# A change to a kernel

A Trainium2 kernel in raw Bass for eight cores. Each change is traced through the code before it is run; then its result is given, and at the end why.

## The inputs

From the reference program:

~~~python
kernel_name = 'mk_sandwich_d1_jaxref_1024_83c07e'
def setup_inputs(seed: int = 0):
    np.random.seed(seed)
    _w = jnp.asarray
    def _L0_attn_setup():
        import jax, jax.numpy as jnp
        import numpy as np
        D_MODEL = 1024
        NUM_HEADS = 16
        WINDOW = 128
        DISP = WINDOW // 2
        SHIFTED = True
        NEG = -9000000000000000.0
        def _create_mask(w):
            m = np.ones((w, w), dtype=np.float32)
            m[:DISP, -DISP:] = 0.0
            m[-DISP:, :DISP] = 0.0
            return jnp.asarray(m)
        key = jax.random.key(seed)
        ks = jax.random.split(key, 5)
        b, s, d = (4, 8192, D_MODEL)
        sc = 1.0 / np.sqrt(d)
        return {'x': jax.random.normal(ks[0], (b, s, d), jnp.float32), 'w_qkv': jax.random.normal(ks[1], (d, 3 * d), jnp.float32) * sc, 'b_qkv': jax.random.normal(ks[2], (3 * d,), jnp.float32) * 0.02, 'w_o': jax.random.normal(ks[3], (d, d), jnp.float32) * sc, 'b_o': jax.random.normal(ks[4], (d,), jnp.float32) * 0.02}
    _L0_attn_in = _L0_attn_setup()
    def _L0_ffn_setup():
        import jax, jax.numpy as jnp
        import numpy as np
        B, S, D = (2, 2048, 1024)
        I = 512
        E = 16
        TOP_K = 2
        def _mlp(x, wg, wu, wd):
            return jnp.einsum('bsi,id->bsd', jax.nn.silu(x @ wg) * (x @ wu), wd)
        key = jax.random.key(seed)
        ks = jax.random.split(key, 10)
        sc_d = 1.0 / np.sqrt(D)
        sc_i = 1.0 / np.sqrt(I)
        return {'x': jax.random.normal(ks[0], (B, S, D), dtype=jnp.float32), 'gate_w': jax.random.normal(ks[1], (D, E), dtype=jnp.float32) * sc_d, 'gate_b': jnp.zeros((E,), dtype=jnp.float32), 'shared_wg': jax.random.normal(ks[2], (D, I), dtype=jnp.float32) * sc_d, 'shared_wu': jax.random.normal(ks[3], (D, I), dtype=jnp.float32) * sc_d, 'shared_wd': jax.random.normal(ks[4], (I, D), dtype=jnp.float32) * sc_i, 'experts_wg': jax.random.normal(ks[5], (E, D, I), dtype=jnp.float32) * sc_d, 'experts_wu': jax.random.normal(ks[6], (E, D, I), dtype=jnp.float32) * sc_d, 'experts_wd': jax.random.normal(ks[7], (E, I, D), dtype=jnp.float32) * sc_i}
    _L0_ffn_in = _L0_ffn_setup()
    _d = {
        "L0_attn_x": _L0_attn_in["x"],
        "L0_attn_w_qkv": _L0_attn_in["w_qkv"],
        "L0_attn_b_qkv": _L0_attn_in["b_qkv"],
        "L0_attn_w_o": _L0_attn_in["w_o"],
        "L0_attn_b_o": _L0_attn_in["b_o"],
        "L0_ffn_gate_w": _L0_ffn_in["gate_w"],
        "L0_ffn_gate_b": _L0_ffn_in["gate_b"],
        "L0_ffn_shared_wg": _L0_ffn_in["shared_wg"],
        "L0_ffn_shared_wu": _L0_ffn_in["shared_wu"],
        "L0_ffn_shared_wd": _L0_ffn_in["shared_wd"],
        "L0_ffn_experts_wg": _L0_ffn_in["experts_wg"],
        "L0_ffn_experts_wu": _L0_ffn_in["experts_wu"],
        "L0_ffn_experts_wd": _L0_ffn_in["experts_wd"],
    }
    _x0 = _d["L0_attn_x"]
    _d["L0_attn_x"] = jax.random.normal(jax.random.fold_in(jax.random.key(seed), 1), (8, 4096, 1024), dtype=_x0.dtype)
    del _x0
    return _d
~~~

## The kernel

This version passes the check below. Parts that the changes do not touch are left out, as marked.

~~~python
from contextlib import ExitStack
import numpy as np
import concourse.bass as bass
import concourse.mybir as mybir
F32 = mybir.dt.float32
HALF = mybir.dt.float16
I32 = mybir.dt.int32
U8 = mybir.dt.uint8
NPHALF = np.float16
AF = mybir.ActivationFunctionType
ALU = mybir.AluOpType
AX = mybir.AxisListType
D = 1024
NE = 16
DI = 512
NQ = 2
ST = 128 * NQ
NSEG = 2 * NQ
NSLOT = 4
NCH = 24
NX = 7
GB = 4
C_REV, C_THR, C_LOW, C_J, C_P = 0, 16, 48, 304, 384
NCF = 385
NJ = 80
NOH = 6
SH_SLOT = (NE + 1) % NSLOT
NYB = 5
def build(ntok):
    nc = bass.Bass("TRN2", target_bir_lowering=False)
    NT = ntok // 128
    NG = NT // NQ
    NTILE = 2 * NT + NE - 1
    NSTEP = NTILE - NSLOT + 1
    NSH = NT
    xh = nc.dram_tensor("x", [ntok, D], F32, kind="ExternalInput")
    wqkv = nc.dram_tensor("wqkv", [D, 3 * D], F32, kind="ExternalInput")
    wo = nc.dram_tensor("wo", [D, D], F32, kind="ExternalInput")
    gatew = nc.dram_tensor("gatew", [D, NE], F32, kind="ExternalInput")
    swg = nc.dram_tensor("swg", [D, DI], F32, kind="ExternalInput")
    swu = nc.dram_tensor("swu", [D, DI], F32, kind="ExternalInput")
    swd = nc.dram_tensor("swd", [DI, D], F32, kind="ExternalInput")
    ewg = nc.dram_tensor("ewg", [NE, D, DI], F32, kind="ExternalInput")
    ewu = nc.dram_tensor("ewu", [NE, D, DI], F32, kind="ExternalInput")
    ewd = nc.dram_tensor("ewd", [NE, DI, D], F32, kind="ExternalInput")
    bqk = nc.dram_tensor("bqk", [128, 16], F32, kind="ExternalInput")
    bvcol = nc.dram_tensor("bvcol", [128, 8], F32, kind="ExternalInput")
    borow = nc.dram_tensor("borow", [1, D], F32, kind="ExternalInput")
    gbrow = nc.dram_tensor("gbrow", [1, NE], F32, kind="ExternalInput")
    consth = nc.dram_tensor("consth", [128, 512], HALF, kind="ExternalInput")
    constf = nc.dram_tensor("constf", [128, NCF], F32, kind="ExternalInput")
    outh = nc.dram_tensor("out", [ntok, D], F32, kind="ExternalOutput")
    x2h = nc.dram_tensor("x2h", [ntok, D], F32)
    z2h = nc.dram_tensor("z2h", [ntok, D], HALF)
    yh = nc.dram_tensor("yh", [NTILE * 128, D], F32)
    scr = nc.dram_tensor("scr", [NE + 1, 128, NCH * 512], HALF)
# ... lines 57 to 61 left out
    def sb(name, shape, dt, stack=ctx):
        return stack.enter_context(nc.sbuf_tensor(name, shape, dt))
    def sem(name):
        return ctx.enter_context(nc.semaphore(name))
# ... lines 66 to 104 left out
    wqkv_sb = sb("wqkv_sb", [128, 8, 3 * D], HALF, ctx_a)
    wo_sb = sb("wo_sb", [128, 8, D], HALF, ctx_a)
    xr = sb("xr", [128, NX, D], F32, ctx_a)
    z1_tm = sb("z1_tm", [128, 2, D], HALF, ctx_a)
    z1_fm = sb("z1_fm", [128, 8, ST], HALF, ctx_a)
    qf = sb("qf", [128, 8, ST], HALF, ctx_a)
    kf = sb("kf", [128, 8, ST], HALF, ctx_a)
    vt = sb("vt", [128, NQ, D], HALF, ctx_a)
    of = sb("of", [128, 8, ST], HALF, ctx_a)
    ctx_f = ExitStack()
    bobf = sb("bobf", [128, D], F32, ctx_f)
# ... lines 116 to 118 left out
    psb = sb("psb", [128, 2, 512], HALF, ctx_a)
    pts = sb("pts", [128, 2, 512], HALF, ctx_a)
    bvm = sb("bvm", [128, 8, 128], HALF, ctx_a)
    bobs = sb("bobs", [128, D], HALF, ctx_a)
    esel = sb("esel", [128, 128], HALF, ctx_a)
    gatew_sb = sb("gatew_sb", [128, 8, NE], HALF, ctx_a)
    bqk_sb = sb("bqk_sb", [128, 16], F32, ctx_a)
# ... lines 126 to 168 left out
    psa = ctx.enter_context(nc.psum_tensor("PSA", [128, 8, 512], F32))
    PS = psa.ap()
    PSH = psa.ap().bitcast(HALF)
    s_cst = sem("s_cst")
    s_bias = sem("s_bias")
    s_wqkv = sem("s_wqkv")
    s_wo_ld = sem("s_wo_ld")
    s_gw = sem("s_gw")
    s_conv0 = sem("s_conv0")
    s_conv1 = sem("s_conv1")
    s_x = [sem(f"s_xld{i}") for i in range(NX)]
    s_x2st = [sem(f"s_x2st{i}") for i in range(4)]
    s_z2st = [sem("s_z2st0"), sem("s_z2st1")]
    s_w0 = [sem(f"s_w0_{i}") for i in range(NSLOT)]
    s_wl = [sem(f"s_wl{i}") for i in range(NSLOT)]
    s_zg = [sem(f"s_zg{i}") for i in range(4)]
    s_cvs = sem("s_cvs")
    s_shw = sem("s_shw")
    s_yst = [sem(f"s_yst{i}") for i in range(3)]
    s_y1 = [sem(f"s_y1_{i}") for i in range(NYB)]
    s_y2 = [sem(f"s_y2_{i}") for i in range(NYB)]
    s_x2l = [sem(f"s_x2l{i}") for i in range(3)]
    s_ost = [sem("s_ost0"), sem("s_ost1")]
    s_tr1 = sem("s_tr1")
    s_qk = sem("s_qk")
    s_v = sem("s_v")
    s_s = sem("s_s")
    s_pt = sem("s_pt")
    s_pv = sem("s_pv")
    s_wo = sem("s_wo")
    s_tr2 = sem("s_tr2")
    s_gate = sem("s_gate")
    s_bmm = sem("s_bmm")
    s_rank = sem("s_rank")
    s_ix = sem("s_ix")
    s_zt = sem("s_zt")
    s_up = sem("s_up")
    s_ht = sem("s_ht")
    s_dn0 = sem("s_dn0")
    s_dn = sem("s_dn")
    s_su = sem("s_su")
    s_sd = sem("s_sd")
    s_qkev = sem("s_qkev")
    s_exp = sem("s_exp")
    s_of = sem("s_of")
    s_ge = sem("s_ge")
    s_z1 = sem("s_z1")
    s_z1fm = sem("s_z1fm")
    s_vev = sem("s_vev")
    s_t2 = sem("s_t2")
    s_gl = sem("s_gl")
    s_z2 = sem("s_z2")
    s_yfm = sem("s_yfm")
    s_gs = sem("s_gs")
    s_ya = sem("s_ya")
# ... lines 224 to 227 left out
    s_bvm = sem("s_bvm")
    s_bob = sem("s_bob")
    s_sub = sem("s_sub")
    s_p = sem("s_p")
    s_ptev = sem("s_ptev")
    s_x2 = sem("s_x2")
    s_glb = sem("s_glb")
    s_cnt = sem("s_cnt")
# ... lines 236 to 250 left out
    def kpf(s):
        return s.rearrange("(k p) f -> p k f", p=128)
    def flat(t):
        return t.rearrange("p a b -> p (a b)")
    def rows(dram, t, n):
        return dram[128 * t:128 * (t + n), :].rearrange("(q p) d -> p q d", p=128)
    def n_of(j, ring):
        return j // ring + 1
    def prog_gpsimd(gp):
        gp.memset(epsc[:, :], 1e-5).then_inc(s_eps, 1)
        for h in range(4):
            gp.dma_start(out=wqkv_sb[:, 2 * h:2 * h + 2, :],
                         in_=wq_r[:, 2 * h:2 * h + 2, :]).then_inc(s_wqkv, 16)
        gp.dma_start(out=wo_sb[:, :, :], in_=kpf(wo)).then_inc(s_wo_ld, 16)
        gp.dma_start(out=gatew_sb[:, :, :], in_=kpf(gatew)).then_inc(s_gw, 16)
        gp.memset(bobs[:, :], 0.0)
        gp.memset(esel[:, :], 0.0)
        gp.drain()
        gp.memset(esel[0:1, :], 1.0)
        gp.memset(esel[32:33, :], 1.0).then_inc(s_sel, 1)
        gp.dma_start(out=scr[NE][:, 0:4096].rearrange("p (k f) -> p k f", f=512),
                     in_=kpf(swg)).then_inc(s_cvs, 16)
# ... lines 273 to 276 left out
        for e in range(NE):
            s_conv = s_conv0 if e < NSLOT - 1 else s_conv1
            if e >= 1:
                gp.wait_ge(s_x2, NQ * e)
            gp.dma_start(out=scr[e][:, 0:4096].rearrange("p (k f) -> p k f", f=512),
                         in_=kpf(ewg[e])).then_inc(s_conv, 16)
# ... lines 283 to 306 left out
    def prog_sync(sp):
        def load_x(t):
            sp.dma_start(out=xr[:, t % NX, :], in_=xh[128 * t:128 * (t + 1), :]
                         ).then_inc(s_x[t % NX], 16)
# ... lines 311 to 323 left out
        for t in range(NT):
            if t == NT - NQ:
                sp.wait_ge(s_cvs, 48)
                sp.wait_ge(s_v, 4 * NG)
                sp.dma_start(out=wslot[:, 0, :].bitcast(HALF), in_=scr[NE]).then_inc(s_shw, 16)
                sp.wait_ge(s_conv0, 16 * 3 * (NSLOT - 1))
                sp.dma_start(out=wslot[:, 1, :].bitcast(HALF), in_=scr[0]).then_inc(s_w0[0], 16)
            sp.wait_ge(s_x2, t + 1)
            sp.dma_start(out=x2h[128 * t:128 * (t + 1), :], in_=xr[:, t % NX, :]
                         ).then_inc(s_x2st[t % 4], 16)
# ... lines 334 to 336 left out
            if t + NX < NT:
                sp.wait_ge(s_x2st[t % 4], 16 * n_of(t, 4))
                load_x(t + NX)
        sp.wait_ge(s_wo, NT)
        for r in range(4):
            sp.wait_ge(s_x2st[r], 16 * (NT // 4))
# ... lines 343 to 370 left out
        def load_x2(t):
            sp.dma_start(out=x2b[:, t % 3, :], in_=x2h[128 * t:128 * (t + 1), :]
                         ).then_inc(s_x2l[t % 3], 16)
# ... lines 374 to 383 left out
    def prog_tensor(pe):
        def mm8(out, lhs, rhs):
            last = None
            for kc in range(8):
                last = pe.matmul(out, lhs(kc), rhs(kc), start=(kc == 0), stop=(kc == 7))
            return last
        def z1_tr(g, q):
            t = NQ * g + q
            pe.wait_ge(s_z1, t + 1)
            if g == 0 and q == 0:
                pe.wait_ge(s_cst, 32)
            if q == 0 and g >= 2:
                pe.wait_ge(s_yfm, NQ * (g - 2))
                pe.wait_ge(s_ptev, 4 * (g - 1))
            elif q == 0 and g == 1:
                pe.wait_ge(s_z1fm, 2)
            else:
                pe.wait_ge(s_z1fm, t)
            for c in range(8):
                last = pe.transpose(PSH[:, 4, 128 * c:128 * c + 128],
                                    z1_tm[:, t % 2, 128 * c:128 * c + 128], ids)
            last.then_inc(s_tr1, 1)
        def qk(g, c):
            if c == 0:
                pe.wait_ge(s_z1fm, NQ * (g + 1))
            if c >= 2:
                pe.wait_ge(s_qkev, 16 * g + 2 * c - 2)
            elif g >= 1:
                pe.wait_ge(s_vev, 4 * (g - 1) + 3 + c)
            for which in range(2):
                off = 1024 * which + 128 * c
                last = mm8(PS[:, c % 2, ST * which:ST * which + ST],
                           lambda kc: wqkv_sb[:, kc, off:off + 128], lambda kc: z1_fm[:, kc, :])
            last.then_inc(s_qk, 1)
        def v_half(g, vi):
            q, half = vi // 2, vi % 2
            if vi < 2:
                pe.wait_ge(s_qkev, 16 * g + 14 + 2 * vi)
            else:
                pe.wait_ge(s_vev, 4 * g + vi - 1)
            mm8(PS[:, vi % 2, :], lambda kc: z1_fm[:, kc, 128 * q:128 * q + 128],
                lambda kc: wqkv_sb[:, kc, 2048 + 512 * half:2048 + 512 * half + 512]
                ).then_inc(s_v, 1)
        def scores(g, p):
            pe.wait_ge(s_qkev, 16 * g + 4 * p + 4)
            if 4 * g + p >= 2:
                pe.wait_ge(s_sub, 4 * g + p - 1)
            b = 2 + p % 2
            for ci in range(2):
                c = 2 * p + ci
                for s in range(NSEG):
                    o = ST * ci + 64 * s
                    pe.matmul(PS[0:64, b, o:o + 64],
                              qf[0:64, c, 64 * s:64 * s + 64], kf[0:64, c, 64 * s:64 * s + 64],
                              start=True, stop=True, tile_position=(0, 0))
                    last = pe.matmul(PS[64:128, b, o:o + 64],
                                     qf[64:128, c, 64 * s:64 * s + 64],
                                     kf[64:128, c, 64 * s:64 * s + 64],
                                     start=True, stop=True, tile_position=(64, 64))
            last.then_inc(s_s, 1)
        def p_tr(g, p):
            pe.wait_ge(s_p, 4 * g + p + 1)
            if p == 0:
                if g + 1 < NG:
                    pe.wait_ge(s_z1fm, NQ * (g + 2))
                else:
                    pe.wait_ge(s_yfm, NQ * (g - 1))
                    pe.wait_ge(s_ptev, 4 * g)
            elif p < 3 or g == 0:
                pe.wait_ge(s_ptev, 4 * g + p)
            else:
                pe.wait_ge(s_yfm, NQ * (g - 1) + 1)
            for blk in range(4):
                last = pe.transpose(PSH[:, 4, 128 * blk:128 * blk + 128],
                                    psb[:, p % 2, 128 * blk:128 * blk + 128], ids)
            last.then_inc(s_pt, 1)
        def pv(g, p):
            pe.wait_ge(s_ptev, 4 * g + p + 1)
            if p == 0:
                pe.wait_ge(s_vev, 4 * (g + 1))
            if 4 * g + p >= 1:
                pe.wait_ge(s_of, 4 * g + p)
            for parity in range(2):
                pe.drain()
                for ci in range(2):
                    c = 2 * p + ci
                    for s in range(parity, NSEG, 2):
                        tq = s // 2
                        for hp in range(2):
                            last = pe.matmul(
                                PS[64 * hp:64 * hp + 64, 5, ST * ci + 64 * s:ST * ci + 64 * s + 64],
                                vt[64 * parity:64 * parity + 64, tq,
                                   128 * c + 64 * hp:128 * c + 64 * hp + 64],
                                pts[64 * parity:64 * parity + 64, p % 2,
                                    ST * ci + 128 * tq + 64 * hp:ST * ci + 128 * tq + 64 * hp + 64],
                                start=True, stop=True, tile_position=(64 * parity, 64 * hp))
            last.then_inc(s_pv, 1)
            pe.drain()
        def out_proj(t):
            g, q = t // NQ, t % NQ
            pe.wait_ge(s_of, 4 * (g + 1))
            if t == 0:
                pe.wait_ge(s_bob, 1)
            else:
                pe.wait_ge(s_x2, t)
            if q == 0 and g >= 1:
                pe.wait_ge(s_gl, g)
            for jh in range(2):
                pe.matmul(PS[:, 6 + jh, :], esel[:, :], bobs[:, 512 * jh:512 * jh + 512],
                          start=True, stop=False)
                for c in range(8):
                    last = pe.matmul(PS[:, 6 + jh, :], of[:, c, 128 * q:128 * q + 128],
                                     wo_sb[:, c, 512 * jh:512 * jh + 512], start=False,
                                     stop=(c == 7))
            last.then_inc(s_wo, 1)
        def z2_tr(t):
            pe.wait_ge(s_z2, t + 1)
            g, q = t // NQ, t % NQ
            if g + 1 < NG:
                pe.wait_ge(s_ptev, 4 * (g + 1) + 3 + q)
            elif q == 0:
                pe.wait_ge(s_ptev, 4 * NG)
                pe.wait_ge(s_yfm, t)
            else:
                pe.wait_ge(s_yfm, t)
            for c in range(8):
                last = pe.transpose(PSH[:, 4, 128 * c:128 * c + 128],
                                    z2_tm[:, t % 2, 128 * c:128 * c + 128], ids)
            last.then_inc(s_tr2, 1)
        def gate(g):
            pe.wait_ge(s_yfm, NQ * (g + 1))
            pe.wait_ge(s_x2, NQ * (g + 1))
            if g == 0:
                pe.wait_ge(s_gw, 16)
            for q in range(NQ):
                t = NQ * g + q
                last = mm8(PS[:, 6, NE * q:NE * q + NE],
                           lambda kc: z2_fm[:, kc, 128 * t:128 * t + 128],
                           lambda kc: gatew_sb[:, kc, :])
            last.then_inc(s_gate, 1)
        z1_tr(0, 0)
        z1_tr(0, 1)
        pe.wait_ge(s_wqkv, 64)
        for c in range(8):
            qk(0, c)
        for vi in range(4):
            v_half(0, vi)
        for i in range(NG + 1):
            now, nxt, prv = i < NG, i + 1 < NG, i >= 1
            if now:
                scores(i, 0)
            if nxt:
                z1_tr(i + 1, 0)
            if prv:
                out_proj(NQ * (i - 1))
            if nxt:
                z1_tr(i + 1, 1)
            if now:
                scores(i, 1)
            if nxt:
                qk(i + 1, 0)
                qk(i + 1, 1)
            if now:
                p_tr(i, 0)
                scores(i, 2)
            if prv:
                out_proj(NQ * (i - 1) + 1)
            if now:
                pv(i, 0)
            if nxt:
                qk(i + 1, 2)
                qk(i + 1, 3)
            if now:
                p_tr(i, 1)
                scores(i, 3)
                pv(i, 1)
            if nxt:
                qk(i + 1, 4)
            if now:
                p_tr(i, 2)
            if nxt:
                qk(i + 1, 5)
            if now:
                pv(i, 2)
            if prv:
                z2_tr(NQ * (i - 1))
            if nxt:
                qk(i + 1, 6)
            if now:
                p_tr(i, 3)
            if nxt:
                qk(i + 1, 7)
            if now:
                pv(i, 3)
            if nxt:
                v_half(i + 1, 0)
            if prv:
                z2_tr(NQ * (i - 1) + 1)
            if nxt:
                v_half(i + 1, 1)
                v_half(i + 1, 2)
            if prv:
                gate(i - 1)
            if nxt:
                v_half(i + 1, 3)
            if i == 0:
                pe.wait_ge(s_bvm, 1)
                pe.wait_ge(s_wo_ld, 16)
                for jh in range(2):
                    last = mm8(PS[:, 6 + jh, :], lambda c: bvm[:, c, :],
                               lambda c: wo_sb[:, c, 512 * jh:512 * jh + 512])
                last.then_inc(s_bmm, 1)
        def shared_up(gi):
            sg, i = gi // 4, gi % 4
            if gi >= 2:
                pe.wait_ge(s_sh, gi - 1)
            for which in range(2):
                base = 8192 * which + 256 * i
                last = mm8(PS[:, 2 + 2 * (gi % 2) + which, :],
                           lambda k: wslot[:, 0, base + 1024 * k:base + 1024 * k + 256].bitcast(HALF),
                           lambda k: z2_fm[:, k, 512 * sg:512 * sg + 512])
            last.then_inc(s_su, 1)
        pe.wait_ge(s_shw, 16)
        pe.wait_ge(s_yfm, NT)
        pe.wait_ge(s_sub, 4 * NG)
        pe.wait_ge(s_of, 4 * NG)
        shared_up(0)
        pe.wait_ge(s_cnt, NG // GB)
        pe.wait_ge(s_vev, 4 * NG)
        pe.matmul(PS[:, 0, :], ustr, flat(cnt[:, :, :]), start=True, stop=False)
        pe.matmul(PS[:, 0, :], ones, flat(cum[:, 0:NT, :]), start=False, stop=True)
        pe.matmul(PS[:, 1, 0:NE], ones, cum[:, NT, :], start=True, stop=True).then_inc(s_rank, 1)
        shared_up(1)
        for gi in range(2, NSH):
# ... lines 618 to 625 left out
        def z_tr(j):
            pe.wait_ge(s_zg[j % 4], 16 * n_of(j, 4))
            if j >= 1:
                pe.wait_ge(s_zfm, j)
            else:
                pe.wait_ge(s_sh, NSH)
            for c in range(8):
                last = pe.transpose(PSH[:, 0, 128 * c:128 * c + 128],
                                    zt[:, j % 4, 128 * c:128 * c + 128], ids)
            last.then_inc(s_zt, 1)
        def weights_of(j):
            pe.reg_load(r_slot, t_slot[0:1, j:j + 1])
            return pe.snap(r_slot, min_val=0, max_val=NSLOT - 1)
        def chunk(v_slot, i):
            ch = wslot[:, bass.ds(v_slot, 1), 1024 * i:1024 * (i + 1)]
            return ch.rearrange("p a f -> p (a f)").bitcast(HALF)
        def address_of(mm):
            return bass.RegisterHandle(mm.ins.ins[0].regref, pe.engine)
        def up(j, v_slot):
            pe.wait_ge(s_zfm, j + 1)
            if j < NSLOT:
                for s in range(j + 1):
                    pe.wait_ge(s_w0[s], 16)
            else:
                pe.wait_ge(s_wl[(j - NSLOT) % NSLOT], 16 * n_of(j - NSLOT, NSLOT))
            if j >= 2:
# ... lines 652 to 662 left out
        def h_tr(j):
            pe.wait_ge(s_h, j + 1)
            if j >= 1:
                pe.wait_ge(s_hfm, j)
            for i in range(4):
                last = pe.transpose(PSH[:, 1, 128 * i:128 * i + 128],
                                    hb[:, j % 2, 128 * i:128 * i + 128], ids)
            last.then_inc(s_ht, 1)
        def down(j, v_slot):
            pe.wait_ge(s_hfm, j + 1)
            if j >= 1:
                pe.wait_ge(s_yd, j)
                pe.wait_ge(s_ya, j)
            else:
                pe.wait_ge(s_idx, 1)
            for half in range(2):
                for i in range(4):
# ... lines 680 to 682 left out
                    pe.free_register(address_of(mm))
                mm.then_inc(s_dn0 if half == 0 else s_dn, 1)
        def forget(v_slot, first):
            n = int(first.name.split("_")[-1])
            pe.free_register(bass.RegisterHandle(f"PE_tmp_{n - 2}", pe.engine))
            pe.free_register(v_slot.val)
# ... lines 689 to 718 left out
    def prog_scalar(act):
        def norm(stage, t, rs, nm, src, dst):
            k = 2 * stage + t % 2
            act.wait_ge(s_var[stage], t + 1)
            act.activation(out=rs, in_=mva[:, k, 1:2], func=AF.Ln, bias=epsc[:, 0:1], scale=1.0)
            act.drain()
            act.activation(out=rs, in_=rs, func=AF.Exp, scale=-0.5)
            act.drain()
            act.activation(out=nm, in_=ngm[:, k:k + 1], func=AF.Identity, bias=0.0, scale=rs)
            act.drain()
            return act.activation(out=dst, in_=src, func=AF.Identity, bias=nm, scale=rs)
        def ln1(t):
            if t >= 2:
                act.wait_ge(s_tr1, t - 1)
            norm(0, t, rsa[:, t % 2:t % 2 + 1], nma[:, t % 2:t % 2 + 1],
                 xr[:, t % NX, :], z1_tm[:, t % 2, :]).then_inc(s_z1, 1)
        def ln2(t):
            ps = PS[:, 6:8, :].rearrange("p a b -> p (a b)")
            norm(1, t, rsa[:, 2 + t % 2:3 + t % 2], nma[:, 2 + t % 2:3 + t % 2], ps, ps
                 ).then_inc(s_t2, 1)
        def ln3(t):
            if t >= 2:
                act.wait_ge(s_z2st[t % 2], 16 * (t // 2))
                act.wait_ge(s_tr2, t - 1)
            norm(2, t, rstd3[:, t:t + 1], nmr3[:, t:t + 1], xr[:, t % NX, :], z2_tm[:, t % 2, :]
                 ).then_inc(s_z2, 1)
        def copy(out, src):
            return act.activation(out=out, in_=src, func=AF.Identity, bias=0.0, scale=1.0)
        def z1_evac(t):
            act.wait_ge(s_tr1, t + 1)
            if t % 2 == 0 and t >= 2:
                act.wait_ge(s_v, 2 * t)
            copy(z1_fm[:, :, 128 * (t % 2):128 * (t % 2) + 128],
                 PSH[:, 4, :].rearrange("p (a c) -> p a c", c=128)).then_inc(s_z1fm, 1)
        def z2_evac(t):
            act.wait_ge(s_tr2, t + 1)
            copy(z2_fm[:, :, 128 * t:128 * t + 128],
                 PSH[:, 4, :].rearrange("p (a c) -> p a c", c=128)).then_inc(s_yfm, 1)
        def qk_evac(g, c):
            act.wait_ge(s_qk, 8 * g + c + 1)
            if g >= 1:
                act.wait_ge(s_s, 4 * (g - 1) + c // 2 + 1)
            act.activation(out=qf[:, c, :], in_=PS[:, c % 2, 0:ST], func=AF.Identity,
                           bias=bqk8[:, c:c + 1], scale=0.125).then_inc(s_qkev, 1)
            act.activation(out=kf[:, c, :], in_=PS[:, c % 2, ST:2 * ST], func=AF.Identity,
                           bias=bqk_sb[:, 8 + c:9 + c], scale=1.0).then_inc(s_qkev, 1)
        def v_evac(g, vi):
            act.wait_ge(s_v, 4 * g + vi + 1)
            if g >= 1:
                act.wait_ge(s_pv, 4 * g)
            copy(vt[:, vi // 2, 512 * (vi % 2):512 * (vi % 2) + 512], PS[:, vi % 2, :]
                 ).then_inc(s_vev, 1)
        def exps(g, p):
            act.wait_ge(s_sub, 4 * g + p + 1)
            if 4 * g + p >= 2:
                act.wait_ge(s_pt, 4 * g + p - 1)
            act.activation(out=psb[:, p % 2, :], in_=sm[:, p % 2, :],
                           func=AF.Exp).then_inc(s_exp, 1)
        def o_evac(g, p):
            act.wait_ge(s_pv, 4 * g + p + 1)
            if g >= 1:
                act.wait_ge(s_wo, NQ * g)
            copy(of[:, 2 * p:2 * p + 2, :], PS[:, 5, :].rearrange("p (a c) -> p a c", c=ST)
                 ).then_inc(s_of, 1)
        def logits(g):
            n = g // GB
            q0 = NQ * (g % GB)
            act.wait_ge(s_gate, g + 1)
            if n >= 2:
                act.wait_ge(s_glb, n - 1)
            copy(glr[:, n % 2, q0:q0 + NQ, :],
                 PS[:, 6, 0:NQ * NE].rearrange("p (q e) -> p q e", e=NE)).then_inc(s_gl, 1)
        def gate_exp(n):
            act.wait_ge(s_glb, n + 1)
            act.activation(out=ge[:, :, :], in_=gl[:, :, :], func=AF.Exp,
                           scale=-1.0).then_inc(s_ge, 1)
        act.wait_ge(s_eps, 1)
        ln1(0)
        ln1(1)
        z1_evac(0)
        z1_evac(1)
        ln1(2)
        ln1(3)
        act.wait_ge(s_bq8, 1)
        for c in range(8):
            qk_evac(0, c)
        for vi in range(4):
            v_evac(0, vi)
        for i in range(NG + 1):
            now, nxt, prv = i < NG, i + 1 < NG, i >= 1
            a = NQ * (i - 1)
            if nxt:
                z1_evac(NQ * (i + 1))
            if now:
                exps(i, 0)
            if nxt:
                z1_evac(NQ * (i + 1) + 1)
            if prv:
                ln2(a)
            if now:
                exps(i, 1)
            if nxt:
                qk_evac(i + 1, 0)
                qk_evac(i + 1, 1)
            if now:
                exps(i, 2)
            if prv:
                ln3(a)
            if now:
                o_evac(i, 0)
            if prv:
                ln2(a + 1)
            if nxt:
                qk_evac(i + 1, 2)
                qk_evac(i + 1, 3)
            if now:
                o_evac(i, 1)
                exps(i, 3)
            if nxt:
                qk_evac(i + 1, 4)
            if prv:
                ln3(a + 1)
            if nxt:
                qk_evac(i + 1, 5)
            if now:
                o_evac(i, 2)
            if prv:
                z2_evac(a)
            if nxt:
                qk_evac(i + 1, 6)
                qk_evac(i + 1, 7)
            if now:
                o_evac(i, 3)
            if nxt:
                v_evac(i + 1, 0)
            if prv:
                z2_evac(a + 1)
            if nxt:
                v_evac(i + 1, 1)
            if i + 2 < NG:
                ln1(NQ * (i + 2))
            if nxt:
                v_evac(i + 1, 2)
            if prv:
                logits(i - 1)
            if nxt:
                v_evac(i + 1, 3)
            if i + 2 < NG:
                ln1(NQ * (i + 2) + 1)
            if i > GB and i % GB == 1:
                gate_exp(i // GB - 1)
        gate_exp(NG // GB - 1)
        for gi in range(NSH):
            act.wait_ge(s_su, gi + 1)
            if gi == 20:
                for r in range(2):
                    act.wait_ge(s_z2st[r], 16 * (NT // 2))
            act.activation(out=hss[:, gi // 4, gi % 4, :], in_=PS[:, 2 + 2 * (gi % 2), :],
                           func=AF.Silu).then_inc(s_sgs, 1)
        def silu(j):
            act.wait_ge(s_up, j + 1)
            if j >= 2:
                act.wait_ge(s_h, j - 1)
            act.activation(out=gs[:, j % 2, :], in_=PS[:, 2 + 2 * (j % 2), :],
                           func=AF.Silu).then_inc(s_gs, 1)
        silu(0)
        for j in range(NTILE):
            if j + 1 < NTILE:
                silu(j + 1)
            act.wait_ge(s_dn, j + 1)
            if j >= 3:
                act.wait_ge(s_yst[j % 3], 16 * n_of(j - 3, 3))
            act.activation(out=ysb[:, j % 3, 512:1024], in_=PS[:, 7, :], func=AF.Identity,
                           bias=0.0, scale=1.0).then_inc(s_ya, 1)
            act.wait_ge(s_yd, j + 1)
# ... lines 894 to 896 left out
        def norm3(t):
            act.wait_ge(s_x2l[t % 3], 16 * n_of(t, 3))
            if t >= 2:
                act.wait_ge(s_o, t - 1)
            act.activation(out=acc[:, t % 2, :], in_=x2b[:, t % 3, :], func=AF.Identity,
                           bias=nmr3[:, t:t + 1], scale=rstd3[:, t:t + 1]).then_inc(s_z2f, 1)
# ... lines 903 to 921 left out
    def prog_vector(v):
        def stats(dst, src):
            v.drain()
            v.bn_stats(bnst[:, 0, :], src[:, 0:512])
            v.bn_stats(bnst[:, 1, :], src[:, 512:1024])
            v.drain()
            return v.bn_aggr(dst, flat(bnst.ap()))
        def norm_stats(stage, t, src):
            k = 2 * stage + t % 2
            stats(mva[:, k, :], src)
            v.drain()
            v.tensor_scalar(out=ngm[:, k:k + 1], in0=mva[:, k, 0:1], scalar1=-1.0, scalar2=None,
                            op0=ALU.mult, op1=ALU.bypass).then_inc(s_var[stage], 1)
        def stats1(t):
            if t >= 2:
                v.wait_ge(s_z1, t - 1)
            v.wait_ge(s_x[t % NX], 16 * n_of(t, NX))
            norm_stats(0, t, xr[:, t % NX, :])
        def stats2(t):
            v.wait_ge(s_wo, t + 1)
            norm_stats(1, t, PS[:, 6:8, :].rearrange("p a b -> p (a b)"))
        def x2_add(t):
            v.wait_ge(s_t2, t + 1)
            x = xr[:, t % NX, :]
            v.tensor_tensor(out=x, in0=PS[:, 6:8, :].rearrange("p a b -> p (a b)"), in1=x,
                            op=ALU.add).then_inc(s_x2, 1)
        def stats3(t):
            if t >= 2:
                v.wait_ge(s_z2, t - 1)
            norm_stats(2, t, xr[:, t % NX, :])
        def sub_max(g, p):
            sc = PS[:, 2 + p % 2, :].rearrange("p (s t) -> p s t", t=64)
            v.wait_ge(s_s, 4 * g + p + 1)
            v.tensor_reduce(mx[:, p % 2, :], sc, axis=AX.X, op=ALU.max)
            v.drain()
            if 4 * g + p >= 2:
                v.wait_ge(s_exp, 4 * g + p - 1)
            v.tensor_tensor(out=sm[:, p % 2, :].rearrange("p (s t) -> p s t", t=64), in0=sc,
                            in1=mx[:, p % 2, :].unsqueeze(2).broadcast_to([128, 8, 64]),
                            op=ALU.subtract).then_inc(s_sub, 1)
        def normalise(g, p):
            pr = psb[:, p % 2, :].rearrange("p (s t) -> p s t", t=64)
            v.wait_ge(s_exp, 4 * g + p + 1)
            v.drain()
            v.tensor_reduce(ssum[:, :], pr, axis=AX.X, op=ALU.add)
            v.drain()
            v.reciprocal(rr[:, :], ssum[:, :])
            v.drain()
            v.tensor_tensor(out=pr, in0=pr, in1=rr[:, :].unsqueeze(2).broadcast_to([128, 8, 64]),
                            op=ALU.mult).then_inc(s_p, 1)
        def pt_evac(g, p):
            v.wait_ge(s_pt, 4 * g + p + 1)
            if 4 * g + p >= 2:
                v.wait_ge(s_pv, 4 * g + p - 1)
            v.tensor_copy(pts[:, p % 2, :], PSH[:, 4, 0:512]).then_inc(s_ptev, 1)
        nt = GB * NQ
        def over_q(col):
            return col.unsqueeze(2).broadcast_to([128, nt, NE])
# ... lines 980 to 992 left out
        def gating_bias(n):
            v.wait_ge(s_gl, GB * (n + 1))
            v.drain()
            v.tensor_tensor(out=gl[:, :, :], in0=glr[:, n % 2, :, :],
                            in1=gbb[:, :].unsqueeze(1).broadcast_to([128, nt, NE]),
                            op=ALU.add).then_inc(s_glb, 1)
        def gating_first(n):
            o1 = oh1[:, nt * n:nt * (n + 1), :]
            v.wait_ge(s_ge, n + 1)
            v.tensor_scalar(out=ge[:, :, :], in0=ge[:, :, :], scalar1=1.0, scalar2=None,
                            op0=ALU.add, op1=ALU.bypass)
            v.drain()
            v.reciprocal(gl[:, :, :], ge[:, :, :])
            v.drain()
            first_best(o1, m1)
            v.scalar_tensor_tensor(out=gl[:, :, :], in0=o1, scalar=-2.0, in1=gl[:, :, :],
                                   op0=ALU.mult, op1=ALU.add)
            v.drain()
# ... lines 1011 to 1023 left out
        def gating_count(n):
            for t in range(nt * n, nt * (n + 1)):
                last = v.tensor_tensor(out=cum[:, t + 1, :], in0=cum[:, t, :], in1=cnt[:, t, :],
                                       op=ALU.add)
                if t + 1 < nt * (n + 1):
                    v.drain()
            last.then_inc(s_cnt, 1)
        stats1(0)
        stats1(1)
        v.wait_ge(s_cst, 32)
        v.tensor_scalar(out=bqk8[:, :], in0=bqk_sb[:, 0:8], scalar1=0.125, scalar2=None,
                        op0=ALU.mult, op1=ALU.bypass).then_inc(s_bq8, 1)
        v.memset(cum[:, 0, :], 0.0)
        stats1(2)
        stats1(3)
        v.wait_ge(s_bias, 80)
        v.tensor_copy(bvm[:, :, :], bvc[:, :].unsqueeze(2).broadcast_to([128, 8, 128])
                      ).then_inc(s_bvm, 1)
        for i in range(NG + 1):
            now, prv = i < NG, i >= 1
            a = NQ * (i - 1)
            if now:
                sub_max(i, 0)
                normalise(i, 0)
            if prv:
                stats2(a)
            if now:
                sub_max(i, 1)
            if prv:
                x2_add(a)
            if now:
                pt_evac(i, 0)
                normalise(i, 1)
                sub_max(i, 2)
            if prv:
                stats3(a)
            if now:
                normalise(i, 2)
            if prv:
                stats2(a + 1)
            if now:
                pt_evac(i, 1)
            if prv:
                x2_add(a + 1)
            if now:
                sub_max(i, 3)
            if prv:
                stats3(a + 1)
            if now:
                pt_evac(i, 2)
                normalise(i, 3)
            if i + 2 < NG:
                stats1(NQ * (i + 2))
            if now:
                pt_evac(i, 3)
            if i + 2 < NG:
                stats1(NQ * (i + 2) + 1)
            if i == 0:
                v.wait_ge(s_bmm, 1)
                for r in (0, 32):
                    v.tensor_tensor(out=bobf[r:r + 1, :], in0=bobf[r:r + 1, :],
                                    in1=PS[r:r + 1, 6:8, :].rearrange("p a b -> p (a b)"),
                                    op=ALU.add)
                v.drain()
                v.wait_ge(s_sel, 1)
                v.tensor_copy(bobs[0:1, :], bobf[0:1, :])
                v.tensor_copy(bobs[32:33, :], bobf[32:33, :])
                v.drain()
                v.tensor_tensor(out=bobs[32:33, :], in0=bobf[32:33, :], in1=bobs[32:33, :],
                                op=ALU.subtract).then_inc(s_bob, 1)
            n = (i - 1) // GB - 1
            if n >= 0:
                if i % GB == 1:
                    gating_bias(n)
                elif i % GB == 2:
                    gating_first(n)
                elif i % GB == 3:
                    gating_second(n)
                else:
                    gating_count(n)
        n = NG // GB - 1
        gating_bias(n)
        gating_first(n)
# ... lines 1107 to 1183 left out
        def shared_gate_up(gi):
            h = hss[:, gi // 4, gi % 4, :]
            v.wait_ge(s_sgs, gi + 1)
            v.tensor_tensor(out=h, in0=h, in1=PS[:, 3 + 2 * (gi % 2), :],
                            op=ALU.mult).then_inc(s_sh, 1)
        for gi in range(NSH):
            if 3 * gi < 2 * NT:
                for i in range(3 * gi, min(3 * gi + 3, 2 * NT)):
                    one_hot(i)
            elif 3 * gi < 2 * NT + 3:
                v.wait_ge(s_ix, 2 * NT)
                v.tensor_scalar(out=ixf[:, :], in0=PS[:, 6, NJ:2 * NJ], scalar1=128.0,
# ... lines 1196 to 1200 left out
        def z_evac(j):
            v.wait_ge(s_zt, j + 1)
            if j >= 2:
                v.wait_ge(s_up, j - 1)
            v.tensor_copy(zfm[:, j % 2, :], PSH[:, 0, 0:D]).then_inc(s_zfm, 1)
        def gate_up(j):
            v.wait_ge(s_gs, j + 1)
            if j >= 2:
                v.wait_ge(s_ht, j - 1)
            v.tensor_tensor(out=hb[:, j % 2, :], in0=gs[:, j % 2, :],
                            in1=PS[:, 3 + 2 * (j % 2), :], op=ALU.mult).then_inc(s_h, 1)
        def h_evac(j):
            v.wait_ge(s_ht, j + 1)
            if j >= 2:
                v.wait_ge(s_dn, j - 1)
            v.tensor_copy(hfm[:, j % 2, :], PSH[:, 1, 0:DI]).then_inc(s_hfm, 1)
        def y_evac(j):
            v.wait_ge(s_dn0, j + 1)
            if j >= 3:
                v.wait_ge(s_yst[j % 3], 16 * n_of(j - 3, 3))
            v.tensor_copy(ysb[:, j % 3, 0:512], PS[:, 6, :]).then_inc(s_yd, 1)
# ... lines 1222 to 1251 left out
        def finish(t):
            v.wait_ge(s_o, t + 1)
            v.scalar_tensor_tensor(out=ob[:, t % 2, :], in0=ob[:, t % 2, :],
                                   scalar=mr4[:, t % 2:t % 2 + 1], in1=x2b[:, t % 3, :],
                                   op0=ALU.subtract, op1=ALU.add).then_inc(s_fin, 1)
# ... lines 1257 to 1270 left out
def _permute_wqkv(w_qkv):
    w = np.asarray(w_qkv, np.float32)
    idx = np.zeros(3 * D, np.int64)
    for c in range(8):
        for j in range(128):
            h = 2 * c + (1 if j >= 64 else 0)
            m = j % 64
            idx[128 * c + j] = h * 192 + m
# ... lines 1279 to 1283 left out
def _host_layout(b_qkv, b_o, gate_b):
    bqk = np.zeros((128, 16), np.float32)
    b_qkv = np.asarray(b_qkv, np.float32)
    for c in range(8):
        for p in range(128):
            h = 2 * c + (1 if p >= 64 else 0)
            m = p % 64
            bqk[p, c] = b_qkv[h * 192 + m]
# ... lines 1292 to 1335 left out
~~~

## The check

Each version is built for the chip and then run in the instruction-level simulator with its race detector on. The run must end, and the outputs must be finite and agree with the reference within bounds. A version can fail by a data race, a semaphore race, a deadlock, NaN or inf, wrong values, a read of memory that it has not written, or a refusal by the build. The simulator fills memory that was never written with NaN and refuses most reads of bytes that still belong to an earlier tile. The race detector takes semaphore waits and drains, with what follows from them, as order. Queue order serves between TensorE's matmuls and transposes, except in the row-tile case below; on another engine it does not order a compute instruction's write after an earlier compute instruction's read, whatever the distance. It also counts as data races, when nothing orders them, two engines on one PSUM bank and 32-partition quadrant, reads included; two matmuls from different row tiles of one tiling mode into one bank and quadrant; and two Pool instructions in which different Q7 cores both read or both write the same 16 partitions, the cores being counted from each operand's start partition. A wait on an engine's compute instruction covers its earlier compute instructions. Most reads of SBUF or PSUM bytes last written under another tensor's name are refused, padding included.

## Change 1, to the kernel above

~~~diff
--- before.py
+++ after.py
@@ -194,6 +194,7 @@
     s_v = sem("s_v")
     s_s = sem("s_s")
     s_pt = sem("s_pt")
+    s_pva = sem("s_pva")
     s_pv = sem("s_pv")
     s_wo = sem("s_wo")
     s_tr2 = sem("s_tr2")
@@ -457,45 +458,46 @@
                 last = pe.transpose(PSH[:, 4, 128 * blk:128 * blk + 128],
                                     psb[:, p % 2, 128 * blk:128 * blk + 128], ids)
             last.then_inc(s_pt, 1)
-        def pv(g, p):
-            pe.wait_ge(s_ptev, 4 * g + p + 1)
-            if p == 0:
-                pe.wait_ge(s_vev, 4 * (g + 1))
-            if 4 * g + p >= 1:
-                pe.wait_ge(s_of, 4 * g + p)
-            for parity in range(2):
-                pe.drain()
-                for ci in range(2):
-                    c = 2 * p + ci
-                    for s in range(parity, NSEG, 2):
-                        tq = s // 2
-                        for hp in range(2):
-                            last = pe.matmul(
-                                PS[64 * hp:64 * hp + 64, 5, ST * ci + 64 * s:ST * ci + 64 * s + 64],
-                                vt[64 * parity:64 * parity + 64, tq,
-                                   128 * c + 64 * hp:128 * c + 64 * hp + 64],
-                                pts[64 * parity:64 * parity + 64, p % 2,
-                                    ST * ci + 128 * tq + 64 * hp:ST * ci + 128 * tq + 64 * hp + 64],
-                                start=True, stop=True, tile_position=(64 * parity, 64 * hp))
-            last.then_inc(s_pv, 1)
-            pe.drain()
-        def out_proj(t):
+        def pv(g, p, parity):
+            if parity == 0:
+                pe.wait_ge(s_ptev, 4 * g + p + 1)
+                if p == 0:
+                    pe.wait_ge(s_vev, 4 * (g + 1))
+                if 4 * g + p >= 1:
+                    pe.wait_ge(s_of, 4 * g + p)
+            else:
+                pe.wait_ge(s_pva, 4 * g + p + 1)
+            for ci in range(2):
+                c = 2 * p + ci
+                for s in range(parity, NSEG, 2):
+                    tq = s // 2
+                    for hp in range(2):
+                        last = pe.matmul(
+                            PS[64 * hp:64 * hp + 64, 5, ST * ci + 64 * s:ST * ci + 64 * s + 64],
+                            vt[64 * parity:64 * parity + 64, tq,
+                               128 * c + 64 * hp:128 * c + 64 * hp + 64],
+                            pts[64 * parity:64 * parity + 64, p % 2,
+                                ST * ci + 128 * tq + 64 * hp:ST * ci + 128 * tq + 64 * hp + 64],
+                            start=True, stop=True, tile_position=(64 * parity, 64 * hp))
+            last.then_inc(s_pva if parity == 0 else s_pv, 1)
+        def out_proj(t, jh):
             g, q = t // NQ, t % NQ
-            pe.wait_ge(s_of, 4 * (g + 1))
-            if t == 0:
-                pe.wait_ge(s_bob, 1)
-            else:
-                pe.wait_ge(s_x2, t)
-            if q == 0 and g >= 1:
-                pe.wait_ge(s_gl, g)
-            for jh in range(2):
-                pe.matmul(PS[:, 6 + jh, :], esel[:, :], bobs[:, 512 * jh:512 * jh + 512],
-                          start=True, stop=False)
-                for c in range(8):
-                    last = pe.matmul(PS[:, 6 + jh, :], of[:, c, 128 * q:128 * q + 128],
-                                     wo_sb[:, c, 512 * jh:512 * jh + 512], start=False,
-                                     stop=(c == 7))
-            last.then_inc(s_wo, 1)
+            if jh == 0:
+                pe.wait_ge(s_of, 4 * (g + 1))
+                if t == 0:
+                    pe.wait_ge(s_bob, 1)
+                else:
+                    pe.wait_ge(s_x2, t)
+                if q == 0 and g >= 1:
+                    pe.wait_ge(s_gl, g)
+            pe.matmul(PS[:, 6 + jh, :], esel[:, :], bobs[:, 512 * jh:512 * jh + 512],
+                      start=True, stop=False)
+            for c in range(8):
+                last = pe.matmul(PS[:, 6 + jh, :], of[:, c, 128 * q:128 * q + 128],
+                                 wo_sb[:, c, 512 * jh:512 * jh + 512], start=False,
+                                 stop=(c == 7))
+            if jh == 1:
+                last.then_inc(s_wo, 1)
         def z2_tr(t):
             pe.wait_ge(s_z2, t + 1)
             g, q = t // NQ, t % NQ
@@ -530,33 +532,43 @@
             v_half(0, vi)
         for i in range(NG + 1):
             now, nxt, prv = i < NG, i + 1 < NG, i >= 1
+            a = NQ * (i - 1)
             if now:
                 scores(i, 0)
             if nxt:
                 z1_tr(i + 1, 0)
             if prv:
-                out_proj(NQ * (i - 1))
+                out_proj(a, 0)
             if nxt:
                 z1_tr(i + 1, 1)
+            if prv:
+                out_proj(a, 1)
             if now:
                 scores(i, 1)
+                p_tr(i, 0)
             if nxt:
                 qk(i + 1, 0)
                 qk(i + 1, 1)
             if now:
-                p_tr(i, 0)
                 scores(i, 2)
-            if prv:
-                out_proj(NQ * (i - 1) + 1)
-            if now:
-                pv(i, 0)
+                pv(i, 0, 0)
             if nxt:
                 qk(i + 1, 2)
+            if now:
+                pv(i, 0, 1)
+            if prv:
+                out_proj(a + 1, 0)
+            if now:
+                p_tr(i, 1)
+            if prv:
+                out_proj(a + 1, 1)
+            if now:
+                scores(i, 3)
+                pv(i, 1, 0)
+            if nxt:
                 qk(i + 1, 3)
             if now:
-                p_tr(i, 1)
-                scores(i, 3)
-                pv(i, 1)
+                pv(i, 1, 1)
             if nxt:
                 qk(i + 1, 4)
             if now:
@@ -564,28 +576,31 @@
             if nxt:
                 qk(i + 1, 5)
             if now:
-                pv(i, 2)
-            if prv:
-                z2_tr(NQ * (i - 1))
+                pv(i, 2, 0)
+            if prv:
+                z2_tr(a)
             if nxt:
                 qk(i + 1, 6)
             if now:
+                pv(i, 2, 1)
                 p_tr(i, 3)
             if nxt:
                 qk(i + 1, 7)
             if now:
-                pv(i, 3)
+                pv(i, 3, 0)
             if nxt:
                 v_half(i + 1, 0)
-            if prv:
-                z2_tr(NQ * (i - 1) + 1)
+            if now:
+                pv(i, 3, 1)
             if nxt:
                 v_half(i + 1, 1)
+            if prv:
+                z2_tr(a + 1)
+            if nxt:
                 v_half(i + 1, 2)
+                v_half(i + 1, 3)
             if prv:
                 gate(i - 1)
-            if nxt:
-                v_half(i + 1, 3)
             if i == 0:
                 pe.wait_ge(s_bvm, 1)
                 pe.wait_ge(s_wo_ld, 16)
@@ -808,63 +823,64 @@
             now, nxt, prv = i < NG, i + 1 < NG, i >= 1
             a = NQ * (i - 1)
             if nxt:
-                z1_evac(NQ * (i + 1))
+                z1_evac(a + 4)
             if now:
                 exps(i, 0)
             if nxt:
-                z1_evac(NQ * (i + 1) + 1)
+                z1_evac(a + 5)
             if prv:
                 ln2(a)
+            if nxt:
+                qk_evac(i + 1, 0)
             if now:
                 exps(i, 1)
             if nxt:
-                qk_evac(i + 1, 0)
                 qk_evac(i + 1, 1)
-            if now:
+                qk_evac(i + 1, 2)
+            if now:
+                o_evac(i, 0)
                 exps(i, 2)
             if prv:
                 ln3(a)
-            if now:
-                o_evac(i, 0)
+            if nxt:
+                qk_evac(i + 1, 3)
+            if now:
+                o_evac(i, 1)
             if prv:
                 ln2(a + 1)
             if nxt:
-                qk_evac(i + 1, 2)
-                qk_evac(i + 1, 3)
-            if now:
-                o_evac(i, 1)
+                qk_evac(i + 1, 4)
+            if now:
                 exps(i, 3)
             if nxt:
-                qk_evac(i + 1, 4)
+                qk_evac(i + 1, 5)
+            if prv:
+                z2_evac(a)
+            if nxt:
+                qk_evac(i + 1, 6)
+            if now:
+                o_evac(i, 2)
             if prv:
                 ln3(a + 1)
             if nxt:
-                qk_evac(i + 1, 5)
-            if now:
-                o_evac(i, 2)
-            if prv:
-                z2_evac(a)
-            if nxt:
-                qk_evac(i + 1, 6)
                 qk_evac(i + 1, 7)
+                v_evac(i + 1, 0)
             if now:
                 o_evac(i, 3)
-            if nxt:
-                v_evac(i + 1, 0)
+            if i + 2 < NG:
+                ln1(a + 6)
+            if nxt:
+                v_evac(i + 1, 1)
             if prv:
                 z2_evac(a + 1)
             if nxt:
-                v_evac(i + 1, 1)
+                v_evac(i + 1, 2)
             if i + 2 < NG:
-                ln1(NQ * (i + 2))
-            if nxt:
-                v_evac(i + 1, 2)
+                ln1(a + 7)
+            if nxt:
+                v_evac(i + 1, 3)
             if prv:
                 logits(i - 1)
-            if nxt:
-                v_evac(i + 1, 3)
-            if i + 2 < NG:
-                ln1(NQ * (i + 2) + 1)
             if i > GB and i % GB == 1:
                 gate_exp(i // GB - 1)
         gate_exp(NG // GB - 1)
@@ -1048,13 +1064,14 @@
             if prv:
                 stats2(a)
             if now:
+                pt_evac(i, 0)
                 sub_max(i, 1)
             if prv:
                 x2_add(a)
             if now:
-                pt_evac(i, 0)
                 normalise(i, 1)
                 sub_max(i, 2)
+                pt_evac(i, 1)
             if prv:
                 stats3(a)
             if now:
@@ -1062,22 +1079,19 @@
             if prv:
                 stats2(a + 1)
             if now:
-                pt_evac(i, 1)
+                pt_evac(i, 2)
+                sub_max(i, 3)
             if prv:
                 x2_add(a + 1)
             if now:
-                sub_max(i, 3)
+                normalise(i, 3)
             if prv:
                 stats3(a + 1)
-            if now:
-                pt_evac(i, 2)
-                normalise(i, 3)
-            if i + 2 < NG:
-                stats1(NQ * (i + 2))
             if now:
                 pt_evac(i, 3)
             if i + 2 < NG:
-                stats1(NQ * (i + 2) + 1)
+                stats1(a + 6)
+                stats1(a + 7)
             if i == 0:
                 v.wait_ge(s_bmm, 1)
                 for r in (0, 32):
~~~

### Trace

1. Hunks in order.
   - A new semaphore `s_pva`.
   - `pv` is split by parity (bank 5). Three `pe.drain()` go and a wait on `s_pva` comes in.
   - `out_proj` is split by `jh` (bank 6, then bank 7), with `s_wo` only at `jh == 1`.
   - The TensorE loop is reordered: `p_tr(i,0)` sits before `qk(i+1,0)`, the halves are interleaved, and `gate` comes last.
   - The ScalarE loop is reordered. `z1_evac(a + 4)` and `ln1(a + 6)` are new spellings.
   - The VectorE loop is reordered: `pt_evac(i,0..2)` move earlier, `stats1(a + 6)` and `stats1(a + 7)` sit together.

2. Indices. a = 2(i-1), so a+4 = 2(i+1), a+5 = 2(i+1)+1, a+6 = 2(i+2) and a+7 = 2(i+2)+1. At i=0, a=-2 gives tiles 2, 3, 4, 5, the old ones. ntok is 4096, so NT=32 and NG=16. `a` is defined in all three loops.

3. Do the lost drains leave two row tiles loose in bank 5? Parity 0 uses rows 0:64 and parity 1 rows 64:128, both writing quadrants 0-3. The Trainium skill's PSUM page says different row tiles in one bank need software synchronisation.
   - Parity 1 begins with `pe.wait_ge(s_pva, 4 * g + p + 1)`. The last parity 0 matmul increments it once per (g,p): 1 for (0,0), 2 for (0,1), 64 for (15,3). A wait on it covers the earlier matmuls, and TensorE matmuls complete in program order by the TensorE page.
   - The next parity 0 has `wait_ge(s_of, 4g+p)`. That `o_evac` waited on `s_pv`, which comes from parity 1's last matmul.
   - (0,0) has no predecessor in bank 5. Both directions carry a semaphore, so the drains are replaced.

4. Other row-tiled writes. `scores` puts row tile 0 on partitions 0:64 and row tile 64 on 64:128, different quadrants, behind `s_sub`. `qk(i+1,2)`, between the halves of pv(i,0), writes bank 0; `z2_tr` between the halves of pv(i,2) writes bank 4; `v_half(i+1,0)` between the halves of pv(i,3) writes bank 0. None shares bank 5.

5. Bank 4 order. Both old and new TensorE loops give z1_tr 0, z1_tr 1, p_tr 0, 1, 2, z2_tr(a), p_tr 3, z2_tr(a+1). The waits at i=5 (a=8):
   - z1_tr(6,0) wants `s_yfm` 8 and `s_ptev` 20, p_tr(5,0) wants `s_z1fm` 14, p_tr 1 and 2 want `s_ptev` 21 and 22.
   - z2_tr(8) wants `s_ptev` 23, p_tr 3 wants `s_yfm` 9, z2_tr(9) wants `s_ptev` 24.
   Each names the previous user's evacuation. At i=0, p_tr(0,3) wants `s_ptev` 3. At i=15, p_tr(15,0) wants `s_yfm` 28 and `s_ptev` 60.

6. Banks 6 and 7. `out_proj(t,0)` does all the waiting (`s_x2`, `s_gl`) and `out_proj(t,1)` follows it in the queue. `s_x2 >= t` covers both banks because `x2_add` reads 6:8. `stats2` waits on `s_wo`, counted once after bank 7. `gate` waits on `s_x2` 2(g+1), and the next out_proj on `s_gl`. At i=1 it waits on `s_bob` 1, after the bias matmuls have been read.

7. Banks 0 and 1, and the SBUF operands. qk c>=2 waits for evacuation of c-2, v_half 0 and 1 for `s_qkev` +14 and +16, qk 0 and 1 for the last two `s_vev`. `qk_evac` guards qf/kf by `s_s` 4i + c//2 + 1. `of` is guarded by `s_wo` 2i, `vt` by `s_pv` 4(i+1), `pts` by `s_pv` 4i+p-1, `psb` by `s_pt`, `sm` by `s_exp`. All travel with the moved functions.

8. Can the three queues lock, i=5 as the middle trip? First part.
   - TensorE: scores 0, z1_tr, out_proj(8), scores 1, p_tr 0 (`s_p` 21), qk 0 and 1, scores 2 (`s_sub` 21), pv(0,0) (`s_ptev` 21).
   - VectorE: sub_max 0, normalise 0, stats2(8), pt_evac 0, sub_max 1. normalise 0 needs only exps 0, second on ScalarE. p_tr 0's `s_z1fm` 14 comes from z1_evac(13), before ln2.
   - ScalarE: ln2(8), qk_evac 0, exps 1, qk_evac 1, then qk_evac 2. qk 2 needs `s_qkev` 98 from qk_evac 0. It proceeds.

9. The tightest spot: `o_evac(i,0)` now stands before exps 2 and wants `s_wo` 10, so both halves of out_proj(9), with p_tr 1 between them. p_tr 1 needs `s_p` 22 from normalise 1, after exps 1 and x2_add(8); both precede o_evac 0's needs. VectorE then runs sub_max 2 (scores 2 issued already) and pt_evac 1 (`s_pt` 22). No edge returns to o_evac 0, so exps 2 follows.

10. Rest of i=5.
   - pv(1,0) takes `s_ptev` 22 and `s_of` 21. qk 3 takes qk_evac 1, qk 4 takes qk_evac 2. p_tr 2 takes normalise 2, which takes exps 2.
   - pt_evac 2 precedes sub_max 3, and exps 3 follows qk_evac 4. x2_add(9) takes ln2(9), which follows o_evac 1 and needs stats2(9), before pt_evac 2.
   - z2_evac(8) takes z2_tr(8): `s_z2` 9 from ln3(8), `s_of` 22. o_evac 2 takes pv(2,1), issued after qk 6, which takes qk_evac 4. ln3(9) takes stats3(9), after normalise 3 and exps 3.
   - qk_evac 7 takes qk 7, behind p_tr 3 (`s_p` 24, `s_yfm` 9). v_evac 0 wants `s_pv` 24: pv(3,1) is behind pv(3,0) (`s_ptev` 24, `s_of` 23) and v_half 0 (qk_evac 6). No ScalarE item after v_evac 0 is needed.
   - v_evac 1 takes v_half 1 (qk_evac 7). z2_evac(9), v_evac 2 and 3, then logits match TensorE's z2_tr(9), v_half 2 and 3, gate.

11. Ends. At i=0 no out_proj exists and o_evac has no `s_wo` wait. VectorE reaches `s_bmm` after stats1(4), stats1(5), whose tiles lie in the 7-slot ring. At i=16, ScalarE does z2_evac(30) before ln3(31): z2_tr(30) needs out_proj(31), hence x2_add(30), and `s_z2` 31. All are upstream. Later stats1(a+7) needs the reload after tile a's store. `prog_sync` is partly left out, but what its printed waits need, x2_add(a), comes earlier.

12. Same-engine hazards. `stats` opens with `v.drain()`, which covers x2_add to stats3 and the shared `bnst` between the two adjacent stats1. `normalise` drains before `ssum`. `mx` slots are two sub_max apart with drains between. On ScalarE, `rsa` and `nma` slots reused by ln1 have another norm's drains between.

13. Hand-over to the later phase. `s_v` 64 still follows the last reader of `wqkv_sb`. shared_up waits on `s_yfm`, `s_sub`, `s_of`, covering banks 2-5. Lines reusing other phase-one buffers are partly left out; the final trip changes only the place of z2_evac(30).

14. Weighing. No open access or wait cycle was found. The riskiest new access is parity 1's write into bank 5 without a drain, closed by `pe.wait_ge(s_pva, 4 * g + p + 1)`; next is the order around o_evac 0, closed in step 9. The forecast is a pass.

Verdict before the run: it passes the check (chance of passing: 89 in 100).

### Result

The version passed the check.

## Why change 1 passed

A near version failed with a data race:

~~~text
PsumBankConflict: PSUM bank conflict (core 0): PE WRITE(PSA) and the earlier PE WRITE(PSA) both use PSUM bank 5, partitions 0-31, and nothing orders them: the earlier instruction is PE instruction #283 and engine PE is only synchronized with PE instructions through #244. PSUM collision: two Tensor Engine matmuls from different row tiles (stationary operands at SBUF partitions 0 and 64, tiling mode 64x64) write the same PSUM bank quadrant (partitions 0-63 and 0-63) without ordering. The PE array runs different row tiles of one tiling mode concurrently; on trn2 this is NRT error 1004 (PSUM_COLLISION) at 4 or more fp32 columns per matmul and silently wrong sums at 1-2 columns.
[cut]
~~~

From that version to this one:

~~~diff
--- before.py
+++ after.py
@@ -195,4 +195,5 @@
     s_s = sem("s_s")
     s_pt = sem("s_pt")
+    s_pva = sem("s_pva")
     s_pv = sem("s_pv")
     s_wo = sem("s_wo")
@@ -465,6 +466,6 @@
                 if 4 * g + p >= 1:
                     pe.wait_ge(s_of, 4 * g + p)
-            elif g + 1 == NG:
-                pe.drain()
+            else:
+                pe.wait_ge(s_pva, 4 * g + p + 1)
             for ci in range(2):
                 c = 2 * p + ci
@@ -479,6 +480,5 @@
                                 ST * ci + 128 * tq + 64 * hp:ST * ci + 128 * tq + 64 * hp + 64],
                             start=True, stop=True, tile_position=(64 * parity, 64 * hp))
-            if parity == 1:
-                last.then_inc(s_pv, 1)
+            last.then_inc(s_pva if parity == 0 else s_pv, 1)
         def out_proj(t, jh):
             g, q = t // NQ, t % NQ
~~~

The riskiest place is bank 5 inside `pv`. Parity 0 uses row tile 0 and parity 1 row tile 64, and both write all four quadrants. The rule comes from the PSUM skill page and the message: matmuls from different row tiles of one tiling mode in one bank and quadrant need software ordering, and queue order is not enough.

The old code had `pe.drain()` before each parity. Now parity 1 opens with `pe.wait_ge(s_pva, 4 * g + p + 1)`, and parity 0's last matmul makes exactly that increment. In the other direction, parity 0 waits for `s_of` at 4g+p. The `o_evac` behind that count waited for `s_pv`, raised by parity 1's last matmul.

The near version had neither the semaphore nor the wait: parity 1 ran `pe.drain()` only where `g + 1 == NG`, so groups 0 to 14 of 16 were open. Its message names bank 5, stationary operands at partitions 0 and 64, and PE known only through #244 when the earlier writer is #283. The pair is likely a parity 0 matmul and the parity 1 matmul after it, since the reverse direction is chained through `s_of`. The three hunks replace that partial drain by a wait in every group.

The trace in hindsight. Step 3 decided it: it asked about the two row tiles in bank 5 and closed both directions, with counts 1, 2 and 64 that recount correctly. Step 1's three drains are two printed lines that execute three times per call. Steps 8 to 10 recount as well: `s_qkev` 98, `s_wo` 10, `s_ptev` 24, `s_of` 23. The pass settles the doubts about a wait cycle after the reordering and about bank 4's order in the simulator; a chip run is not run. Steps 11 and 13 rest partly on left-out lines, the hidden part of `prog_sync` and the later phase, and step 2's 4096 tokens per core on the input shape and the core count.

To carry over. When drains between TensorE matmuls of different row tiles of one tiling mode in one PSUM bank and quadrant are removed, check that a semaphore wait or a remaining drain orders each change of row tile, in both directions and in every loop trip.
